# A change to a kernel

A Trainium2 kernel in Tile for eight cores. Each change is traced through the code before it is run; then its result is given, and at the end why.

## The inputs

From the reference program:

~~~python
kernel_name = 'mk_macaron_d1_jaxref_r4_628b62'
_drawn_inputs = setup_float32
def setup_float32(seed: int=0):
    np.random.seed(seed)
    _w = jnp.asarray
    def _L0_attn_setup():
        import jax, jax.numpy as jnp
        import numpy as np
        N_HEAD = 16
        EPS = 1e-05
        ROPE_BASE = 10000.0
        key = jax.random.key(0)
        ks = jax.random.split(key, 6)
        B, T, C = (2, 512, 256)
        s = 0.02
        return {'x': jax.random.normal(ks[0], (B, T, C), dtype=jnp.float32), 'wq': jax.random.normal(ks[1], (C, C), dtype=jnp.float32) * s, 'wk': jax.random.normal(ks[2], (C, C), dtype=jnp.float32) * s, 'wv': jax.random.normal(ks[3], (C, C), dtype=jnp.float32) * s, 'wproj': jax.random.normal(ks[4], (C, C), dtype=jnp.float32) * s, 'g_rms': jnp.ones((C // N_HEAD,), dtype=jnp.float32)}
    _L0_attn_in = _L0_attn_setup()
    def _L0_ffn_setup():
        import jax, jax.numpy as jnp
        import numpy as np
        D_MODEL = 256
        EXPERT_DIM = 1024
        N_EXPERTS = 8
        CAP_FACTOR = 0.5
        key = jax.random.key(0)
        ks = jax.random.split(key, 7)
        inp = {'input': jax.random.normal(ks[0], (4, 1024, D_MODEL), dtype=jnp.float32), 'w_switch': jax.random.normal(ks[1], (D_MODEL, N_EXPERTS), dtype=jnp.float32) * 0.02, 'b_switch': jnp.zeros((N_EXPERTS,), jnp.float32), 'w1': jax.random.normal(ks[2], (N_EXPERTS, D_MODEL, EXPERT_DIM), dtype=jnp.float32) * 0.02, 'b1': jnp.zeros((N_EXPERTS, EXPERT_DIM), jnp.float32), 'w2': jax.random.normal(ks[3], (N_EXPERTS, EXPERT_DIM, D_MODEL), dtype=jnp.float32) * 0.02, 'b2': jnp.zeros((N_EXPERTS, D_MODEL), jnp.float32)}
        return inp
    _L0_ffn_in = _L0_ffn_setup()
    _d = {'L0_attn_x': _L0_attn_in['x'], 'L0_attn_wq': _L0_attn_in['wq'], 'L0_attn_wk': _L0_attn_in['wk'], 'L0_attn_wv': _L0_attn_in['wv'], 'L0_attn_wproj': _L0_attn_in['wproj'], 'L0_attn_g_rms': _L0_attn_in['g_rms'], 'L0_ffn_w_switch': _L0_ffn_in['w_switch'], 'L0_ffn_b_switch': _L0_ffn_in['b_switch'], 'L0_ffn_w1': _L0_ffn_in['w1'], 'L0_ffn_b1': _L0_ffn_in['b1'], 'L0_ffn_w2': _L0_ffn_in['w2'], 'L0_ffn_b2': _L0_ffn_in['b2']}
    _x0 = _d['L0_attn_x']
    _d['L0_attn_x'] = jax.random.normal(jax.random.fold_in(jax.random.key(0), 1), (8, 1024, 256), dtype=_x0.dtype)
    del _x0
    return _d
def setup_float32(seed=0):
    import zlib
    import numpy as np
    out = dict(_drawn_inputs(seed))
    spreads = {'L0_attn_g_rms': (1.0, 0.6),
     'L0_ffn_b_switch': (0.0, 0.1),
     'L0_ffn_b1': (0.0, 0.1),
     'L0_ffn_b2': (0.0, 0.1)}
    factors = {'L0_attn_wq': 4.119, 'L0_attn_wk': 4.151, 'L0_attn_wv': 2.873}
    for name, (base, spread) in spreads.items():
        noise = np.random.default_rng([zlib.crc32(name.encode()), seed]).standard_normal(out[name].shape)
        drawn = base * np.exp(spread * noise) if base else spread * noise
        out[name] = jnp.asarray(drawn.astype(out[name].dtype))
    for name, factor in factors.items():
        out[name] = (out[name] * factor).astype(out[name].dtype)
    return out
def setup_inputs():
    return {k: jnp.asarray(v).astype(jnp.bfloat16) for k, v in setup_float32(0).items()}
~~~

## The kernel

This version passes the check below. Parts that the changes do not touch are left out, as marked.

~~~python
import numpy as np
import ml_dtypes
import concourse.tile as tile
import concourse.bass as bass
from concourse.libnrt import CoreAddress, logical_to_physical_core_id
from concourse.replica_groups import get_dma_mask_from_physical
from concourse import mybir
BF = mybir.dt.bfloat16
F32 = mybir.dt.float32
F16 = mybir.dt.float16
I32 = mybir.dt.int32
ACT = mybir.ActivationFunctionType
OP = mybir.AluOpType
AX = mybir.AxisListType
ET = mybir.EngineType
CH = 512
TOK = 1024
CAP = 512
EPS = 1e-5
SUM_MAX = 1e30
SUM_MIN = 1e-30
def input_shard_spec():
    return {"L0_attn_x": (("core_a", "core_b", "hbm"), None, None)}
# ... lines 24 to 26 left out
    def rb(a):
        u = a.astype(np.float32).view(np.uint32)
        u = ((u + 0x7FFF + ((u >> 16) & 1)) & 0xFFFF0000).astype(np.uint32)
        return u.view(np.float32)
# ... lines 31 to 37 left out
def kernel(tc, ins, outs):
# ... lines 39 to 43 left out
    tri = (p[:, None] < p[None, :]).astype(np.float32)
    blk16 = ((p[:, None] // 16) == (p[None, :] // 16)).astype(np.float32) / 16.0
    gsel = (p[:, None] == (p[None, :] % 16)).astype(np.float32)
    gswp = (p[:, None] == ((p[None, :] + 8) % 16)).astype(np.float32)
    bfc = np.concatenate([ident, tri, np.ones((128, 128), np.float32), blk16, gsel, gswp], axis=1)
    misc = np.zeros((128, 32), np.float32)
# ... lines 50 to 53 left out
    misc[:, 6:8] = -500.0 * (1.0 - misc[:, 4:6])
    misc[:, 8:16] = np.arange(8)[None, :]
    f32c = np.concatenate([ident, misc], axis=1)
    cos16, sin16 = _rope_tables()
    pidm = (np.arange(8)[None, :] < np.arange(8)[:, None]).astype(np.float32)
    t_bfc = nc.inline_tensor(bfc.astype(ml_dtypes.bfloat16), name="c_bf")
    t_f32 = nc.inline_tensor(f32c, name="c_f32")
    t_rope = nc.inline_tensor(np.tile(np.concatenate([cos16, sin16], axis=1), (8, 1)).astype(ml_dtypes.bfloat16), name="c_rope")
    t_pid = nc.inline_tensor(pidm, name="c_pid")
    from contextlib import ExitStack
    with ExitStack() as ctx:
        cp = ctx.enter_context(tc.tile_pool(name="const", bufs=1))
        wp = ctx.enter_context(tc.tile_pool(name="work", bufs=1))
        rp = ctx.enter_context(tc.tile_pool(name="rot", bufs=2))
        psum = {}
        def psum_pool(name, banks):
            if psum:
                psum["stack"].close()
            psum["stack"] = ExitStack()
            psum["pool"] = psum["stack"].enter_context(tc.tile_pool(name=name, bufs=1, space=bass.MemoryType.PSUM))
            psum["banks"] = banks
        psum_pool("psum_head", 8)
        def sbig():
            return psum["pool"].tile([128, 2, 512], F32, tag="s", bufs=2, name="s")
        def fps(dtype=F32, shape=(128, 512)):
            return psum["pool"].tile(list(shape), dtype, tag="f", bufs=psum["banks"], name="f")
        def ops():
            return psum["pool"].tile([128, 512], F32, tag="o", bufs=1, name="o")
        def xps(ex):
            return fps()[:]
        x_sb = cp.tile([128, 8, 256], BF, name="x_sb")
        cbf = cp.tile([128, 768], BF, name="cbf")
# ... lines 86 to 89 left out
        wsw = cp.tile([128, 2, 8], BF, name="wsw")
        nc.sync.dma_start(out=wsw[:], in_=ins["L0_ffn_w_switch"][:].rearrange("(k p) e -> p k e", p=128))
        cf = cp.tile([128, 160], F32, name="cf")
        nc.sync.dma_start(out=cf[:], in_=t_f32[:])
        bsw = cp.tile([128, 8], F32, name="bsw")
        nc.gpsimd.dma_start(out=bsw[:], in_=ins["L0_ffn_b_switch"][:].partition_broadcast(128))
        nc.scalar.preload_act_table_set("natural_log_exp_and_others")
        b2p = cp.tile([128, 256], BF, name="b2p")
        nc.gpsimd.memset(b2p[:], 0.0)
        nc.scalar.dma_start(out=b2p[0:8], in_=ins["L0_ffn_b2"][:, :])
        gz = cp.tile([128, 1], BF, name="gz")
        nc.gpsimd.memset(gz[:], 0.0)
        nc.scalar.dma_start(out=gz[0:16, :], in_=ins["L0_attn_g_rms"][:].rearrange("(d o) -> d o", o=1))
        fp = ctx.enter_context(tc.tile_pool(name="ffn", bufs=1))
        mid = ctx.enter_context(tc.tile_pool(name="mid", bufs=1))
        attention = ExitStack()
        ap = attention.enter_context(tc.tile_pool(name="att", bufs=1))
        qk = ap.tile([128, 2, 1024], BF, name="qk")
        kmt = ap.tile([128, 2, 2, 1024], BF, name="kmt")
        km = [kmt[:, i] for i in range(2)]
        va = ap.tile([128, 8, 16, 32], BF, name="va")
        early = ExitStack()
        ep = early.enter_context(tc.tile_pool(name="early", bufs=1))
        b1s = ep.tile([128, 1024], BF, name="b1s")
        nc.gpsimd.memset(b1s[:], 0.0)
        nc.scalar.dma_start(out=b1s[0:8], in_=ins["L0_ffn_b1"][:, :])
        w1 = cp.tile([128, 8, 2, 1024], BF, name="w1")
        w2 = cp.tile([128, 8, 8, 256], BF, name="w2")
        wnat = ep.tile([128, 4, 2, 256], BF, name="wnat")
        rope = cp.tile([128, 2048], BF, name="rope")
        for e in range(8):
            nc.sync.dma_start(out=w1[:, e], in_=ins["L0_ffn_w1"][e].rearrange("(k p) h -> p k h", p=128))
            nc.sync.dma_start(out=w2[:, e], in_=ins["L0_ffn_w2"][e].rearrange("(p m) d -> p m d", m=8))
            if e == 0:
                for i, nm in enumerate(("wq", "wk", "wv", "wproj")):
                    nc.sync.dma_start(out=wnat[:, i], in_=ins["L0_attn_" + nm][:].rearrange("(b p) c -> p b c", p=128))
                nc.sync.dma_start(out=rope[:], in_=t_rope[:])
        pid = nc.gpsimd.partition_id()
        pmask = cp.tile([1, 8], F32, name="pmask")
        nc.gpsimd.dma_start(out=pmask[:], in_=t_pid[bass.ds(pid, 1), :])
        identb, trib, onesb, blkb, gselb, gswpb = (cbf[:, i * 128:(i + 1) * 128] for i in range(6))
        identf = cf[:, 0:128]
# ... lines 132 to 135 left out
        epsc = cp.tile([128, 1], F32, name="epsc")
        nc.vector.memset(epsc[:], EPS)
        ones_w = cp.tile([128, 8], BF, name="ones_w")
        nc.vector.memset(ones_w[:], 1.0)
        onesh = cp.tile([128, 128], F16, name="onesh")
        nc.vector.memset(onesh[:], 1.0)
        onesf = cp.tile([128, 1], F32, name="onesf")
        nc.vector.memset(onesf[:], 1.0)
        ones1f = cp.tile([1, 128], F32, name="ones1f")
        nc.vector.memset(ones1f[:], 1.0)
        iotaT = cp.tile([128, CH], F16, name="iotaT")
        nc.gpsimd.iota(iotaT[:], [[1, CH]], base=0, channel_multiplier=0, allow_small_or_imprecise_dtypes=True)
        wswf = cp.tile([128, 2, 8], F32, name="wswf")
        nc.vector.tensor_copy(wswf[:], wsw[:])
# ... lines 150 to 152 left out
        csw = cp.tile([128, 8], F32, name="csw")
        nc.vector.tensor_copy(csw[:], pc[:, 0:8])
        def drain(gen):
            while True:
                try:
                    next(gen)
                except StopIteration as stop:
                    return stop.value
        def sorted_buffers(pool, pool1=None, xs0=None):
            d = dict(pool=pool)
            d["xs"] = ([xs0] if xs0 is not None else []) + [pool.tile([128, 2, 2 * CH], BF, name=f"xsc{c}") for c in range(xs0 is not None, 2)]
            d["pool1"] = pool1 = pool1 or pool
            d["perm"] = [(pool, "perm0"), (pool1, "perm1")] if xs0 is None else [(mid, "perm1"), (pool, "perm0")]
            d["ys"] = [(pool, pool1)[c].tile([128, 2, 2 * CH], BF, name=f"ysc{c}") for c in range(2)]
            d["ye"] = [pool.tile([128, 2, 2 * CH], BF, name=f"ye{i}") for i in range(2)]
            for t in d["ye"]:
                nc.gpsimd.memset(t[:], 0.0)
            for t in d["xs"][xs0 is not None:]:
                nc.vector.memset(t[:, :, CH:2 * CH], 0.0)
            return d
        buf_a = sorted_buffers(ep, mid)
        nc.gpsimd.memset(va[:], 1.0)
        xln = wp.tile([128, 8, 256], BF, name="xln")
        x1e = wp.tile([128, 8, 272], F32, name="x1")
        x2e = wp.tile([128, 8, 272], F32, name="x2")
        x1, x2 = x1e[:, :, 0:256], x2e[:, :, 0:256]
        nc.gpsimd.memset(x1e[:, :, 264:272], 0.0)
        b1c = cp.tile([128, 8, 8], F32, name="b1c")
        b2c = cp.tile([128, 2, 8], F32, name="b2c")
        wT = cp.tile([128, 3, 2, 256], BF, name="wT")
        wS = cp.tile([128, 2, 2, 256], BF, name="wS")
        wpT = cp.tile([128, 4, 272], BF, name="wpT")
        gcol = cp.tile([128, 2], F32, name="gcol")
        def bias_prep(wq):
            pb = fps(dtype=BF, shape=(128, 1024))
            for m in range(8):
                nc.tensor.transpose(pb[:, m * 128:(m + 1) * 128], b1s[:].rearrange("p (c m) -> p m c", m=8)[:, m, :], identb)
            nc.vector.tensor_copy(b1c[:], pb[:].rearrange("p (m c) -> p m c", c=128)[:, :, 0:8])
            pb = fps(dtype=BF, shape=(128, 256))
            for k in range(2):
                nc.tensor.transpose(pb[:, k * 128:(k + 1) * 128], b2p[:, k * 128:(k + 1) * 128], identb)
            nc.vector.tensor_copy(b2c[:], pb[:].rearrange("p (k c) -> p k c", c=128)[:, :, 0:8])
        def weight_prep(wq):
            for i in range(3):
                for kc in range(2):
# ... lines 198 to 201 left out
                    if i < 2:
                        v = wT[:, i, kc, :].rearrange("p (h t d) -> p h t d", t=2, d=8)
                        o = wS[:, i, kc, :].rearrange("p (h t d) -> p h t d", t=2, d=8)
                        nc.gpsimd.tensor_copy(o[:, :, 0, :], v[:, :, 1, :])
                        nc.gpsimd.tensor_copy(o[:, :, 1, :], v[:, :, 0, :])
            pg = fps()
            nc.tensor.matmul(pg[:, 0:1], lhsT=gselb, rhs=gz[:], start=True, stop=True)
# ... lines 209 to 212 left out
        wpp = ep.tile([128, 2, 4, 4, 32], BF, name="wpp")
        def spread_projection():
            nc.gpsimd.memset(wpp[:], 0.0)
            for ob in range(2):
                for a in range(2):
                    for b in range(2):
                        v = wnat[:, 3, ob, a * 128:(a + 1) * 128].rearrange("p (r b d) -> p r b d", b=2, d=16)
                        nc.gpsimd.tensor_copy(wpp[:, ob, a * 2 + b, :, 0:16], v[:, :, b, :])
        def projection_prep():
            for g in range(4):
# ... lines 223 to 236 left out
        def moments(src, nb):
            st = rp.tile([128, nb, 6], F32, tag="ln_st", name="ln_st", padded_shape=[128, 8, 6])
            mv = rp.tile([128, nb, 2], F32, tag="ln_mv", name="ln_mv", padded_shape=[128, 8, 2])
# ... lines 240 to 246 left out
            rstd = rp.tile([128, nb], F32, tag="ln_rstd", name="ln_rstd", padded_shape=[128, 8])
            lnv = rp.tile([128, nb], F32, tag="ln_lnv", name="ln_lnv", padded_shape=[128, 8])
            nc.scalar.activation(lnv[:], mv[:, :, 1], ACT.Ln, bias=epsc[:, 0:1])
            nc.scalar.activation(rstd[:], lnv[:], ACT.Exp, scale=-0.5)
            yield
            return mv, rstd
        def normal(src, nb, mv, rstd, out_bf, ex):
            if ex:
                nmr = rp.tile([128, nb], F32, tag="ln_nmr", name="ln_nmr", padded_shape=[128, 8])
                nc.vector.scalar_tensor_tensor(nmr[:], mv[:, :, 0], -1.0, rstd[:], op0=OP.mult, op1=OP.mult)
            for b in range(nb):
                if ex:
                    nc.scalar.activation(out_bf[:, b, :], src[:, b, :], ACT.Identity, bias=nmr[:, b:b + 1], scale=rstd[:, b:b + 1])
                else:
                    nc.vector.tensor_scalar(
                        out_bf[:, b, :], src[:, b, :], mv[:, b, 0:1], rstd[:, b:b + 1], op0=OP.subtract, op1=OP.mult)
            yield
        def products(src, c, exact_bf16, ex):
            dt = BF if exact_bf16 else F32
            pl = psum["pool"].tile([128, 32], F32, tag="f", bufs=psum["banks"], name="pl", padded_shape=[128, 512])
            w = wsw if exact_bf16 else wswf
            for h in range(0, 4, 2):
                xT = fp.tile([128, 512], dt, tag="xT", name="xT", bufs=2, padded_shape=[128, 1024 if exact_bf16 else 512])
                pt = fps(dtype=dt, shape=(128, 512))
                ptv = pt[:].rearrange("p (b k t) -> p b k t", b=2, k=2)
                for b in range(2):
                    for k in range(2):
                        nc.tensor.transpose(ptv[:, b, k, :], src[:, 4 * c + h + b, k * 128:(k + 1) * 128],
                                            identb if exact_bf16 else identf)
                (nc.scalar.copy if ex else nc.vector.tensor_copy)(xT[:], pt[:])
                yield
                for b in range(2):
# ... lines 279 to 281 left out
            yield
            return pl
        def logits(src, c, products_of, L, ex):
            nb, b0 = 4, 4 * c
            src, xl = src[:, b0:b0 + nb, :], xln[:, b0:b0 + nb, :]
            mv, rstd = yield from moments(src, nb)
            S = [128, nb, 8]
            def t8(nm, dtype=F32):
                return rp.tile(S, dtype, name=nm, bufs=2)
            l1 = t8("r_l1")
            nc.vector.tensor_tensor(l1[:], csw[:].unsqueeze(1).to_broadcast(S), mv[:, :, 0:1].to_broadcast(S), op=OP.mult)
            l2 = t8("r_l2")
            products_of(l2[:], l1[:])
            l3 = t8("r_l3")
            nc.vector.tensor_tensor(l3[:], l2[:], rstd[:].unsqueeze(2).to_broadcast(S), op=OP.mult)
            nc.vector.tensor_tensor(L[:, b0:b0 + nb, :], l3[:], bsw[:].unsqueeze(1).to_broadcast(S), op=OP.add)
            yield
            yield from normal(src, nb, mv, rstd, xl, ex)
        def less(pl):
            return lambda to, l1: nc.vector.tensor_tensor(to, pl[:].rearrange("p (b e) -> p b e", e=8), l1, op=OP.subtract)
        def both(src, c, exact_bf16, L, ex):
            pl = yield from products(src, c, exact_bf16, ex)
            yield from logits(src, c, less(pl), L, ex)
        hi, lo = xln[:, 0:4], xln[:, 4:8]
        def split(c):
            nc.gpsimd.tensor_copy(hi, x1[:, 4 * c:4 * c + 4, :])
            nc.gpsimd.tensor_tensor(lo, x1[:, 4 * c:4 * c + 4, :], hi, op=OP.subtract)
            yield
        def raw_products(c):
            xT = []
            for t in (hi, lo):
# ... lines 313 to 319 left out
                xT.append(fp.tile([128, 1024], BF, tag="xT", name="xT", bufs=2))
# ... lines 321 to 334 left out
        def second_logits(c, ex):
            t = x2e[:, 4 * c:4 * c + 4]
            def products_of(to, l1):
                nc.vector.tensor_tensor(to, t[:, :, 264:272], l1, op=OP.subtract)
                nc.vector.tensor_tensor(to, t[:, :, 256:264], to, op=OP.add)
            yield from logits(x2, c, products_of, Lb, ex)
        def routing(tag):
            return dict(oh=wp.tile([128, 8, 8], BF, name="oh" + tag), slot=wp.tile([128, 8], F32, name="slot" + tag),
                        off=wp.tile([128, 2, 2, 8], F32, name="off" + tag), ti=wp.tile([1, 32], I32, name="ti" + tag),
                        tot=wp.tile([128, 8], F32, name="tot" + tag))
        def route(r, L, c):
            S = [128, 4, 8]
            L, oh, slot, off, ti = L[:, 4 * c:4 * c + 4, :], r["oh"][:, 4 * c:4 * c + 4, :], r["slot"][:, 4 * c:4 * c + 4], r["off"], r["ti"]
            def t8(nm, dtype=F32, shape=S):
                return rp.tile(shape, dtype, name=nm, bufs=2)
# ... lines 350 to 353 left out
            cand = t8("r_cand")
            nc.vector.scalar_tensor_tensor(cand[:], lt[:], 64.0, iota8.unsqueeze(1).to_broadcast(S), op0=OP.mult, op1=OP.add)
            best = t8("r_best", shape=[128, 4])
            nc.vector.tensor_reduce(best[:], cand[:], axis=AX.X, op=OP.min)
# ... lines 358 to 372 left out
            s2 = t8("r_s2")
            nc.vector.tensor_tensor(s2[:], prv, oh, op=OP.mult)
            nc.vector.tensor_reduce(slot, s2[:], axis=AX.X, op=OP.add)
            nc.vector.tensor_copy(off[:, c], pr[:, 32:48].rearrange("p (i e) -> p i e", e=8))
            nc.vector.tensor_copy(ti[:, 8 + 8 * c:16 + 8 * c], off[0:1, c, 0, :])
            if c == 0:
                nc.vector.tensor_copy(ti[:, 24:32], off[0:1, 0, 1, :])
            else:
                nc.vector.tensor_tensor(r["tot"][:], off[:, 0, 1, :], off[:, 1, 1, :], op=OP.add)
                nc.vector.tensor_scalar(ti[:, 0:8], r["tot"][0:1, :], 1.0, float(CH), op0=OP.max, op1=OP.min)
            yield
        why = "counts of tokens, clamped to the chunk by the routing"
        def w1t(e, k, m):
            return w1[:, e, k, :].rearrange("p (c m) -> p m c", m=8)[:, m, :]
        def load_regs(ap, engines, lo, hi):
            return nc.values_load_multi_w_load_instructions(ap, engines=engines, min_val=lo, max_val=hi,
                                                            skip_runtime_bounds_check_because=why)[1]
        def counts(r):
            ti = r["ti"]
            wid = load_regs(ti[0:1, 0:8], (ET.DVE, ET.PE, ET.Activation), 1, CH)
            offs = [load_regs(ti[0:1, 8 + 8 * c:16 + 8 * c], (ET.DVE, ET.Pool), 0, CH) for c in range(2)]
            w0 = load_regs(ti[0:1, 24:32], (ET.DVE, ET.Pool), 0, CH)
            r["regs"] = wid, offs, w0
        def slot_diagonals(r, d, c):
            if c == 0:
                r["dg"] = d["pool"].tile([128, 8, 128], F16, name="dg", bufs=1)
            for b in range(4 * c, 4 * c + 4):
                nc.gpsimd.tensor_scalar(r["dg"][:, b, :], identf, r["slot"][:, b:b + 1], None, op0=OP.mult)
        def sort(r, d, c, ex):
            pool, tag = d["perm"][c]
            perm = pool.tile([128, 4, CH], BF, tag=tag, name="perm", bufs=1)
            for b in range(4):
                nc.vector.tensor_scalar(perm[:, b, :], iotaT[:], r["slot"][:, 4 * c + b:4 * c + b + 1], None, op0=OP.is_equal)
                if b % 2:
                    yield
            for k in range(2):
                ps = fps()
                for b in range(4):
                    nc.tensor.matmul(ps[:], lhsT=xln[:, 4 * c + b, k * 128:(k + 1) * 128], rhs=perm[:, b, :],
                                     start=(b == 0), stop=(b == 3))
                (nc.scalar.copy if k and ex else nc.vector.tensor_copy)(d["xs"][c][:, k, 0:CH], ps[:])
                yield
        def experts(r, d):
# ... lines 416 to 419 left out
            def set_shapes(e):
                s_pe, s_v, s_a = nc.tensor.shape_register(e), nc.vector.shape_register(e), nc.scalar.shape_register(e)
                nc.tensor.move_shape([s_pe], [[(1, wid[e])]])
                nc.vector.move_shape([s_v], [[(1, wid[e])]])
                if ex:
                    nc.scalar.move_shape([s_a], [[(1, wid[e])]])
                sh.append((s_pe, s_v, s_a))
            xes, hTs = {}, {}
            def gather(e):
                xe = xes[e] = pool.tile([128, 2, 2 * CH], BF, tag="xe", name="xe", bufs=2)
                nc.vector.tensor_copy(xe[:, :, 0:CH], xs[0][:, :, bass.ds(offs[0][e], CH)])
                nc.vector.tensor_copy(xe[:, :, bass.ds(w0[e], CH)], xs[1][:, :, bass.ds(offs[1][e], CH)])
            def stage1(e):
# ... lines 433 to 435 left out
                hT = hTs[e] = fp.tile([128, 8, CH], BF, tag="hT", name="hT", bufs=2)
                for m in range(8):
                    ph = xps(ex)
                    for k in range(2):
                        nc.tensor.matmul(ph[:, 0:CH].shape_from_register(s_pe), lhsT=w1t(e, k, m),
                                         rhs=xe[:, k, 0:CH].shape_from_register(s_pe), start=(k == 0), stop=(k == 1))
                    if ex and m != 6:
                        nc.scalar.activation(hT[:, m, :].shape_from_register(s_a), ph[:, 0:CH].shape_from_register(s_a),
                                             ACT.Relu, bias=b1c[:, m, e:e + 1])
                    else:
                        nc.vector.tensor_scalar(hT[:, m, :].shape_from_register(s_v), ph[:, 0:CH].shape_from_register(s_v),
                                                b1c[:, m, e:e + 1], 0.0, op0=OP.add, op1=OP.max)
                    if m % 4 == 3:
                        yield
            def stage2(e):
# ... lines 451 to 453 left out
                for dblk in range(2):
                    py = xps(ex)
                    for m in range(8):
                        nc.tensor.matmul(py[:, 0:CH].shape_from_register(s_pe),
                                         lhsT=w2[:, e, m, dblk * 128:(dblk + 1) * 128],
                                         rhs=hT[:, m, :].shape_from_register(s_pe), start=(m == 0), stop=(m == 7))
                    if ex and dblk == 0 and e % 2:
                        nc.scalar.activation(ye[:, dblk, 0:CH].shape_from_register(s_a), py[:, 0:CH].shape_from_register(s_a),
                                             ACT.Identity, bias=b2c[:, dblk, e:e + 1])
                    else:
                        nc.vector.tensor_scalar(ye[:, dblk, 0:CH].shape_from_register(s_v), py[:, 0:CH].shape_from_register(s_v),
                                                b2c[:, dblk, e:e + 1], None, op0=OP.add)
                    if dblk == 0:
                        yield
                (nc.gpsimd if e < 6 else nc.vector).tensor_copy(yo[0][:, :, bass.ds(offs[0][e], CH)], ye[:, :, 0:CH])
                nc.gpsimd.tensor_copy(yo[1][:, :, bass.ds(offs[1][e], CH)], ye[:, :, bass.ds(w0[e], CH)])
                yield
            gather(0)
            yield
            for e in range(9):
                if e < 7:
                    gather(e + 1)
                a = stage1(e) if e < 8 else iter(())
                b = stage2(e - 1) if e else iter(())
                next(a, None)
                next(b, None)
                yield
                next(a, None)
                next(b, None)
                yield
        def unsort_prep(r, d):
# ... lines 485 to 487 left out
            for c in range(2):
                psl = fps()
                nc.tensor.matmul(psl[:], lhsT=onesh[:], rhs=dg[:, 4 * c:4 * c + 4, :].rearrange("p b t -> p (b t)"), start=True, stop=True)
                srow = pool.tile([128, CH], F16, name="srow", bufs=1)
                nc.scalar.copy(srow[:], psl[:])
                yield
                permT = d["perm"][c][0].tile([128, 4, CH], BF, tag=d["perm"][c][1], name="permT", bufs=1)
                r["permT"].append(permT)
                for j in range(4):
                    nc.vector.tensor_scalar(permT[:, j, :], srow[:], pcol[j], None, op0=OP.is_equal)
                yield
        def unsort(r, d, c, emit, act):
            permT, yc, pool = r["permT"][c], d["ys"][c], d["pool"]
            ys = (pool, d["pool1"])[c].tile([128, 4, 256], BF, name="yst", tag=f"yst{c}", bufs=1)
            for h in range(0, 4, 2):
                pt = fps(dtype=BF, shape=(128, 2, 256))
                for j in range(2):
                    for k in range(2):
                        nc.tensor.transpose(pt[:, j, k * 128:(k + 1) * 128], yc[:, k, (h + j) * 128:(h + j + 1) * 128], identb)
                (nc.scalar.copy if act and h else nc.vector.tensor_copy)(ys[:, h:h + 2, :], pt[:])
            yield
            for b in range(4):
# ... lines 510 to 516 left out
        def send_counts(r, tag):
            every = wp.tile([1, 8, 8], F32, name="every" + tag)
            with tc.collective(replica_groups=[list(range(8))], shared_outs=[every[:]], sems=1) as cc:
                (recv,) = cc.sems
                cc.remote_dma_broadcast_einops(every[:], r["tot"][0:1, :], remote_sem=recv, repeat="R p f -> S p R f")
                yield
                cc.wait_inc(recv, 16, acquire=[every[:]])
            yield every
        def keep_half(r, every, tag):
            em = rp.tile([1, 8, 8], F32, name="em", bufs=1)
            nc.vector.tensor_tensor(em[:], every[:], pmask[:].unsqueeze(2).to_broadcast([1, 8, 8]), op=OP.mult)
            b0 = rp.tile([1, 8], F32, name="b0", bufs=1)
            nc.vector.tensor_reduce(b0[:], em[:].rearrange("p r e -> p e r"), axis=AX.X, op=OP.add)
            pb = fps()
            nc.tensor.matmul(pb[:, 0:8], lhsT=ones1f[:], rhs=b0[:], start=True, stop=True)
            base = rp.tile([128, 8], F32, name="base", bufs=1)
# ... lines 533 to 535 left out
            b2 = rp.tile([128, 2, 8], F32, name="bb", bufs=1)
            nc.vector.tensor_tensor(b2[:], base[:].unsqueeze(1).to_broadcast([128, 2, 8]), off[:, :, 0, :], op=OP.subtract)
            nc.vector.tensor_tensor(b2[:, 1, :], b2[:, 1, :], off[:, 0, 1, :], op=OP.add)
            k2 = rp.tile([128, 2, 4, 8], F32, name="k2", bufs=1)
            nc.vector.tensor_tensor(k2[:], r["oh"][:].rearrange("p (c b) e -> p c b e", c=2),
                                    b2[:].unsqueeze(2).to_broadcast([128, 2, 4, 8]), op=OP.mult)
            pos = rp.tile([128, 8], F32, name="pos", bufs=1)
            nc.vector.tensor_reduce(pos[:], k2[:].rearrange("p c b e -> p (c b) e"), axis=AX.X, op=OP.add)
            nc.vector.tensor_tensor(pos[:], pos[:], r["slot"][:], op=OP.add)
            hk = r["hk"] = wp.tile([128, 8], F32, name="hk" + tag)
            nc.vector.tensor_scalar(hk[:], pos[:], float(CAP), 0.5, op0=OP.is_lt, op1=OP.mult)
            yield
        bias_prep(ep)
        La = wp.tile([128, 8, 8], F32, name="La")
        ra = routing("a")
        pls = [drain(products(x_sb, c, True, True)) for c in range(2)]
        for c in range(2):
            drain(logits(x_sb, c, less(pls[c]), La, True))
            drain(route(ra, La, c))
        later = []
        phase = [0]
        busy = [0]
        def together(mains, *fills):
            fills = list(fills)
            left = len(fills)
            with tc.manual_schedule(engines={ET.PE, ET.DVE, ET.Activation, ET.Pool}):
                for main in mains:
                    phase[0] += 1
                    main, need = main if isinstance(main, tuple) else (main, 0)
                    while fills and left - len(fills) < need:
                        drain(fills.pop(0))
                    for _ in main:
                        if later:
                            later.pop(0)()
                        while fills:
                            try:
# ... lines 572 to 576 left out
                phase[0] += 1
                while later:
                    later.pop(0)()
                for f in fills:
                    drain(f)
        def delay(n):
            for _ in range(n):
                yield
# ... lines 585 to 591 left out
        def fill(r, d, tag, to, src, *more):
            sent = send_counts(r, tag)
            next(sent)
            yield from unsort_prep(r, d)
            for m in more:
                yield from m
            every = next(sent)
            drain(sent)
            yield
            yield from keep_half(r, every, tag)
            yield from skip_half(r, tag, to, src)
        def skip_half(r, tag, to, src):
            hd = wp.tile([128, 8], F32, name="hd" + tag)
            nc.vector.tensor_scalar(hd[:], r["hk"][:], -1.0, 0.5, op0=OP.mult, op1=OP.add)
            for g in range(8):
                nc.vector.scalar_tensor_tensor(to[:, g, :], xln[:, g, :], hd[:, g:g + 1], src[:, g, :], op0=OP.mult, op1=OP.add)
                if g % 2:
                    yield
        def emit1(g, py):
            nc.vector.scalar_tensor_tensor(x1[:, g, :], py, ra["hk"][:, g:g + 1], x1[:, g, :], op0=OP.mult, op1=OP.add)
        together([experts(ra, buf_a)], delay(1), fill(ra, buf_a, "a", x1, x_sb, projection_prep()))
        def inputs(hf, ex, xa, xaT):
            src = x1[:, 4 * hf:4 * hf + 4, :]
            mv, rstd = yield from moments(src, 4)
            if ex:
                yield from normal(src[:, 0:2], 2, mv[:, 0:2], rstd[:, 0:2], xa[:, 0:2], False)
                yield from normal(src[:, 2:4], 2, mv[:, 2:4], rstd[:, 2:4], xa[:, 2:4], True)
            else:
                yield from normal(src, 4, mv, rstd, xa, False)
            for k in range(2):
                pt = fps(dtype=BF)
                for b in range(4):
                    nc.tensor.transpose(pt[:, b * 128:(b + 1) * 128], xa[:, b, k * 128:(k + 1) * 128], identb)
                (nc.scalar.copy if ex and k else nc.vector.tensor_copy)(xaT[:, k, :], pt[:, 0:512])
                yield
        def heads(hf, i, a, xaT, temps, ex=False):
# ... lines 628 to 636 left out
            nc.scalar.activation(sq, p0[:, 0:512], ACT.Square)
            nc.vector.tensor_tensor(t1, p0[:, 0:512], rope[:, hf * 512:hf * 512 + 512], op=OP.mult)
            nc.vector.tensor_tensor(t2, p1[:, 0:512], rope[:, 1024 + hf * 512:1024 + hf * 512 + 512], op=OP.mult)
            yield 1
            pm = fps()[:]
            nc.tensor.matmul(pm[:, 0:512], lhsT=blkb, rhs=sq, start=True, stop=True)
            nc.scalar.activation(lnm, pm[:, 0:512], ACT.Ln, bias=epsc[:, 0:1])
            if ex and i:
                rrs = [rr, sq]
                for b in range(2):
                    nc.scalar.activation(rrs[b], lnm, ACT.Exp, scale=-0.5, bias=off_mask[b])
            else:
                nc.scalar.activation(rr, lnm, ACT.Exp, scale=-0.5)
            nc.vector.tensor_tensor(t1, t1, t2, op=OP.add)
            yield 1
            if i == 0:
                nc.vector.tensor_tensor(qk[:, a, hs], t1, rr, op=OP.mult)
            elif ex:
                for b in range(2):
                    nc.vector.tensor_tensor(km[b][:, a, hs], t1, rrs[b], op=OP.mult)
            else:
                for b in range(2):
                    nc.vector.scalar_tensor_tensor(km[b][:, a, hs], t1, par[b], rr, op0=OP.mult, op1=OP.mult)
            yield
        def values_of(hf, xaT):
            for kb in range(4):
                pv = fps()
                for kc in range(2):
                    nc.tensor.matmul(pv[:, 0:256], lhsT=xaT[:, kc, kb * 128:(kb + 1) * 128], rhs=wT[:, 2, kc, :],
                                     start=(kc == 0), stop=(kc == 1))
                nc.vector.tensor_copy(va[:, 4 * hf + kb, :, 0:16], pv[:, 0:256].rearrange("p (h d) -> p h d", d=16))
                if kb % 2:
                    yield 1
        def first_temps():
            g = fp.tile([128, 8, CH], BF, tag="hT", name="hT", bufs=2)
            ln = fp.tile([128, 512], F32, tag="xT", name="lnm", bufs=2)
            return g[:, 0], g[:, 1], g[:, 2], g[:, 3], ln[:]
        def temps():
            def t(nm, bufs=1):
                return ar.tile([128, 512], BF, name=nm, bufs=bufs)[:]
            return t("sq"), t("t1", 2), t("t2"), t("rr"), ar.tile([128, 512], F32, name="lnm", tag="dn")[:]
        first = x2e[:].rearrange("p b d -> p (b d)").bitcast(BF)[:, 0:4 * CH].rearrange("p (a c) -> p a c", c=CH)
        xa0, xaT0 = first[:, 0:2].rearrange("p a (b d) -> p (a b) d", d=256), first[:, 2:4]
        def qkv_second():
            xa = ar.tile([128, 4, 256], BF, name="xa")
            xaT = ar.tile([128, 2, 512], BF, name="xaT")
            yield from inputs(1, False, xa, xaT)
            for i in (1, 0):
                for a in range(2):
                    yield from heads(1, i, a, xaT, temps)
            yield from values_of(1, xaT)
        shuf = [16 + (i % 16) for i in range(32)]
        def attend(q0, nq, kbs, finish):
            per = 512 // nq
            units = [(g, s) for g in range(4) for s in range(0, len(kbs), per)]
            Ps, po = {}, {}
            def scores(u, rp2):
                g, s0 = u
                a, b = g // 2, g % 2
                if rp2 == 0:
                    Ps[u] = ar.tile([128, 4, 512], BF, name="P", tag="P", bufs=3)
                P = Ps[u]
                s = sbig()
                for j in range(2):
                    r = rp2 * 2 + j
                    sl = slice(32 * r, 32 * r + 32)
                    for i in range(per):
                        kb = kbs[s0 + i]
                        nc.tensor.matmul(s[:, j, i * nq:(i + 1) * nq], lhsT=km[b][sl, a, kb * 128:(kb + 1) * 128],
                                         rhs=qk[sl, a, q0:q0 + nq], start=True, stop=True, tile_position=(32 * r, 0))
                nc.scalar.activation(P[:, 2 * rp2:2 * rp2 + 2, :], s[:], ACT.Exp, scale=0.25)
            def values(u):
                g, s0 = u
                a, b = g // 2, g % 2
                if s0 == 0:
                    po[g] = ops()
                P = Ps.pop(u)
                for i in range(per):
                    kb = kbs[s0 + i]
                    for r in range(4):
                        h = 8 * a + 2 * r + b
                        nc.tensor.matmul(po[g][32 * r:32 * r + 32, 0:nq], lhsT=va[:, kb, h, :], rhs=P[:, r, i * nq:(i + 1) * nq],
                                         start=(s0 + i == 0), stop=(s0 + i == len(kbs) - 1), tile_position=(0, 32 * r))
                if s0 + per >= len(kbs):
                    finish(g, po.pop(g))
            for i, u in enumerate(units):
                scores(u, 0)
                yield
                scores(u, 1)
                if i:
                    values(units[i - 1])
                yield
            values(units[-1])
        def store_partial(g, po):
            nc.vector.tensor_copy(osum[:, g, :], po[:])
        yTs = {}
        def normalise(q0, nq, partial):
            def f(g, po):
                if g == 0:
                    yTs[q0] = fp.tile([128, 8, CH], BF, tag="hT", name="yT", bufs=2)
                yT = yTs[q0]
                osb = ar.tile([128, 512], F32, name="osb", tag="osb", bufs=2)
                if partial:
                    nc.vector.tensor_tensor(osb[:, 0:nq], po[:, 0:nq], osum[:, g, 0:nq], op=OP.add)
                else:
                    nc.vector.tensor_copy(osb[:, 0:nq], po[:, 0:nq])
                dn = ar.tile([128, 512], F32, name="dn", tag="dn")
                at = g + 4 * (q0 // 512)
                def extremes():
                    nc.vector.tensor_reduce(sums[:, 0, at:at + 1], dn[:, 0:nq], axis=AX.X, op=OP.max)
                    nc.vector.tensor_reduce(sums[:, 1, at:at + 1], dn[:, 0:nq], axis=AX.X, op=OP.min)
                if g == 3 and not partial:
                    ln = fp.tile([128, 512], F32, tag="xT", name="lns", bufs=2)
                    halves = [slice(i, i + 256) for i in range(0, nq, 256)]
                    for h in halves:
                        nc.vector.stream_shuffle(dn[:, h], osb[:, h], shuf)
                        nc.scalar.activation(ln[:, h], dn[:, h], ACT.Ln)
                        nc.scalar.activation(ln[:, h], ln[:, h], ACT.Exp, scale=-1.0)
                    extremes()
                    for h in halves:
                        nc.vector.tensor_tensor(yT[:, g, h], osb[:, h], ln[:, h], op=OP.mult)
                    return
                later.append(lambda: nc.vector.stream_shuffle(dn[:, 0:nq], osb[:, 0:nq], shuf))
                later.append(extremes)
                for i in range(0, nq, 128):
                    later.append(lambda i=i: nc.vector.reciprocal(dn[:, i:i + 128], dn[:, i:i + 128]))
                later.append(lambda: nc.vector.tensor_tensor(yT[:, g, 0:nq], osb[:, 0:nq], dn[:, 0:nq], op=OP.mult))
            return f
        def project(q0, nq, after):
            while phase[0] <= after or later:
                yield
            yT = yTs[q0]
            for tb in range(nq // 128):
                blk = q0 // 128 + tb
                pr = fps()
                for g in range(4):
                    nc.tensor.matmul(pr[:, 0:272], lhsT=yT[:, g, tb * 128:(tb + 1) * 128], rhs=wpT[:, g, :],
                                     start=(g == 0), stop=(g == 3))
                nc.vector.tensor_tensor(x2e[:, blk, :], pr[:, 0:272], x1e[:, blk, :], op=OP.add)
                yield 1
        drain(unsort(ra, buf_a, 0, emit1, True))
        drain(inputs(0, True, xa0, xaT0))
        for i in (1, 0):
            drain(heads(0, i, 0, xaT0, first_temps, True))
        early.close()
        ar = attention.enter_context(tc.tile_pool(name="attr", bufs=1))
        osum = fp.tile([128, 8, CH], BF, tag="hT", name="osum", bufs=2)
        sums = ar.tile([128, 2, 8], F32, name="sums")
        psum_pool("psum_att", 3)
        start = phase[0]
        Lb = wp.tile([128, 8, 8], F32, name="Lb")
        rb = routing("b")
        xs0 = buf_a["ys"][1]
        def early_sort(ex):
            yield from second_logits(0, ex)
            yield from route(rb, Lb, 0)
            nc.gpsimd.memset(xs0[:, :, CH:2 * CH], 0.0)
            yield from sort(rb, dict(xs=[xs0], perm=[(mid, "perm1")]), 0, ex)
        together([attend(0, 512, [0, 1, 2, 3], store_partial), (attend(0, 512, [4, 5, 6, 7], normalise(0, 512, True)), 6),
                  attend(512, 512, list(range(8)), normalise(512, 512, False))],
                 values_of(0, xaT0), heads(0, 1, 1, xaT0, temps), heads(0, 0, 1, xaT0, temps), unsort(ra, buf_a, 1, emit1, False), split(0), qkv_second(), raw_products(0), project(0, 512, start + 2), raw_products(1), early_sort(False))
        psum_pool("psum_tail", 8)
        drain(project(512, 512, 0))
        def with_maximum():
            yT = fp.tile([128, 8, CH], BF, tag="hT", name="yT", bufs=2)
            kv = fp.tile([128, 8, CH], BF, tag="hT", name="kv", bufs=2)
            ks = kv[:, 0:2].rearrange("p x c -> p (x c)")
            vs = kv[:, 4:6].rearrange("p x (y d) -> p (x y) d", d=128)
            qs = yT[:, 4, 0:128]
            with tc.For_i(0, 8) as blk:
                with tc.For_i(0, 2) as a, tc.For_i(0, 2) as b:
# ... lines 808 to 812 left out
                    for r in range(4):
                        sl = slice(32 * r, 32 * r + 32)
                        s2 = [fps(), fps()]
                        m = rp.tile([128, 3], F32, name="rowmax", bufs=2)
                        P = ar.tile([128, 4, 512], BF, name="P", tag="P", bufs=3)
                        PT = ar.tile([128, 4, 512], BF, name="P", tag="P", bufs=3)
# ... lines 819 to 823 left out
                        nc.vector.tensor_tensor(m[:, 2:3], m[:, 0:1], m[:, 1:2], op=OP.max)
                        nc.vector.tensor_scalar(m[:, 2:3], m[:, 2:3], -0.25, None, op0=OP.mult)
                        for i in range(2):
                            nc.scalar.activation(P[:, i, :], s2[i][:], ACT.Exp, scale=0.25, bias=m[:, 2:3])
# ... lines 828 to 834 left out
                    osb = ar.tile([128, 512], F32, name="osb", tag="osb", bufs=2)
                    dn = ar.tile([128, 512], F32, name="dn", tag="dn")
                    nc.vector.tensor_copy(osb[:, 0:128], po[:, 0:128])
                    nc.vector.stream_shuffle(dn[:, 0:128], osb[:, 0:128], shuf)
                    nc.vector.reciprocal(dn[:, 0:128], dn[:, 0:128])
                    nc.vector.tensor_tensor(yT[:].rearrange("p g t -> p (g t)")[:, bass.ds(a * 1024 + b * 512, 128)], osb[:, 0:128], dn[:, 0:128], op=OP.mult)
                pr = fps()
                for g in range(4):
                    nc.tensor.matmul(pr[:, 0:272], lhsT=yT[:, g, 0:128], rhs=wpT[:, g, :], start=(g == 0), stop=(g == 3))
                at = bass.ds(blk * 272, 272)
                nc.vector.tensor_tensor(x2e[:].rearrange("p b d -> p (b d)")[:, at], pr[:, 0:272], x1e[:].rearrange("p b d -> p (b d)")[:, at], op=OP.add)
        ext = rp.tile([128, 4], F32, name="ext", bufs=1)
        nc.vector.tensor_reduce(ext[:, 0:1], sums[:, 0, :], axis=AX.X, op=OP.max)
        nc.vector.tensor_reduce(ext[:, 1:2], sums[:, 1, :], axis=AX.X, op=OP.min)
        nc.vector.tensor_scalar(ext[:, 2:3], ext[:, 0:1], SUM_MAX, None, op0=OP.is_gt)
        nc.vector.scalar_tensor_tensor(ext[:, 3:4], ext[:, 1:2], SUM_MIN, ext[:, 2:3], op0=OP.is_lt, op1=OP.add)
        pe = fps()
        nc.tensor.matmul(pe[0:1, 0:1], lhsT=ext[:, 3:4], rhs=onesf[:], start=True, stop=True)
        unsafe = rp.tile([1, 1], I32, name="unsafe", bufs=1)
# ... lines 854 to 863 left out
        lp = ctx.enter_context(tc.tile_pool(name="late", bufs=1))
# ... lines 865 to 870 left out
        def emit2(g, z):
            nc.vector.scalar_tensor_tensor(x3[:, g, :], z, rb["hk"][:, g:g + 1], x2[:, g, :], op0=OP.mult, op1=OP.add)
        pid_s = nc.sync.partition_id()
        PIECE = 2
        pieces = 8 // PIECE
        allx = [x1e[:].rearrange("p b d -> p (b d)").bitcast(BF)[:, 0:4096].rearrange("p (r c) -> p r c", r=8)]
        allx += [lp.tile([128, 8, PIECE * 256], BF, name=f"allx{i}")[:] for i in range(1, pieces)]
        def assemble(cc, i):
            blocks = slice(PIECE * i, PIECE * (i + 1))
            mine = x3[:, blocks, :].rearrange("p b d -> p (b d)")
            for arm in tc.SwitchCoreId([ET.Pool], n=128):
                rank = arm.logical % 8
                first = arm.logical - rank
                def route_to(src, dst):
                    a, b = (logical_to_physical_core_id(c, arm.node_id_4) for c in (src, dst))
                    return CoreAddress.from_physical(b), get_dma_mask_from_physical(a, b)
                if rank:
                    to, mask = route_to(arm.logical, first)
                    cc.remote_dma(allx[i][:, rank, :], mine, remote_sem=cc.sems[i], pid=to.pnc, routing_id=to.rid, dma_engine_mask=mask)
                else:
                    if i == 0:
                        cc.wait_entry_barrier(synchronizes=allx)
                    n = sum(bin(route_to(first + r, first)[1]).count("1") for r in range(1, 8))
                    cc.wait_inc(cc.sems[i], n, acquire=[allx[i]])
            with tc.If(pid_s == 0):
                for r in range(8):
                    src = allx[i][:, r, :].rearrange("p (b d) -> p b d", d=256) if r else x3[:, blocks, :]
                    nc.sync.dma_start(out=out_d[r, PIECE * 128 * i:PIECE * 128 * (i + 1)].rearrange("(b p) d -> p b d", p=128), in_=src)
        together([experts(rb, buf_b)], delay(1), fill(rb, buf_b, "b", x2, x2))
        with tc.collective(replica_groups=[list(range(8))], shared_outs=allx, sems=pieces) as cc:
            for c in range(2):
                rest = unsort(rb, buf_b, c, emit2, True)
                next(rest)
                for i in range(pieces // 2):
                    for _ in range(PIECE):
                        next(rest, None)
                    assemble(cc, pieces // 2 * c + i)
                drain(rest)
        psum["stack"].close()
~~~

## The check

Each version is built for the chip and then run in the instruction-level simulator with its race detector on. The run must end, and the outputs must be finite and agree with the reference within bounds. A version can fail by a data race, a semaphore race, a deadlock, NaN or inf, wrong values, a read of memory that it has not written, or a refusal by the build. The simulator fills memory that was never written with NaN and refuses most reads of bytes that still belong to an earlier tile. Tile gives a tile its slot at its first write; tiles of one tag take their slots in the order in which the code first writes them, while other ready work may be reordered; a deadlock over slots is found when the kernel is built.

## Change 1, to the kernel above

~~~diff
--- before.py
+++ after.py
@@ -730,6 +730,7 @@
         def store_partial(g, po):
             nc.vector.tensor_copy(osum[:, g, :], po[:])
         yTs = {}
+        RECIPROCAL = 0x7EF311C7
         def normalise(q0, nq, partial):
             def f(g, po):
                 if g == 0:
@@ -741,6 +742,8 @@
                 else:
                     nc.vector.tensor_copy(osb[:, 0:nq], po[:, 0:nq])
                 dn = ar.tile([128, 512], F32, name="dn", tag="dn")
+                rz = ar.tile([128, 512], F32, name="rz")
+                rt = ar.tile([128, 512], F32, name="rt")
                 at = g + 4 * (q0 // 512)
                 def extremes():
                     nc.vector.tensor_reduce(sums[:, 0, at:at + 1], dn[:, 0:nq], axis=AX.X, op=OP.max)
@@ -758,6 +761,19 @@
                     return
                 later.append(lambda: nc.vector.stream_shuffle(dn[:, 0:nq], osb[:, 0:nq], shuf))
                 later.append(extremes)
+                if g % 2 == 0 and (partial or g == 0):
+                    x, z, t, y = dn[:, 0:nq], rz[:, 0:nq], rt[:, 0:nq], osb[:, 0:nq]
+                    def guess():
+                        nc.gpsimd.tensor_scalar(z.bitcast(I32), x.bitcast(I32), -1.0, float(RECIPROCAL), op0=OP.mult, op1=OP.add)
+                    def refine(two):
+                        nc.gpsimd.tensor_tensor(t, x, z, op=OP.mult)
+                        nc.gpsimd.tensor_scalar(t, t, two, -1.0, op0=OP.add, op1=OP.mult)
+                        nc.gpsimd.tensor_tensor(z, t, z, op=OP.mult)
+                    later.append(guess)
+                    for two in (-2.0,) * 3:
+                        later.append(lambda two=two: refine(two))
+                    later.append(lambda: nc.gpsimd.tensor_tensor(yT[:, g, 0:nq], y, z, op=OP.mult))
+                    return
                 for i in range(0, nq, 128):
                     later.append(lambda i=i: nc.vector.reciprocal(dn[:, i:i + 128], dn[:, i:i + 128]))
                 later.append(lambda: nc.vector.tensor_tensor(yT[:, g, 0:nq], osb[:, 0:nq], dn[:, 0:nq], op=OP.mult))
~~~

### Trace

1. The diff.
 - Hunk 1 adds the Python constant `RECIPROCAL = 0x7EF311C7`.
 - Hunk 2 adds `rz` and `rt`, F32 [128, 512], in pool `ar`, each under its own name as tag and with bufs=1. Both `tile()` calls run on every call of `f`.
 - Hunk 3 gives groups 0 and 2 of the partial call, and group 0 of the other, a Pool path. It takes a bit-trick guess into `rz`, three refinements through `rt`, and a product into `yT`. It touches `dn`, `osb`, `rz`, `rt` and `yT`, with no PSUM and no explicit semaphores.

2. Is the arithmetic right? `guess` computes bits(z) = 0x7EF311C7 - bits(x) through a multiply by -1.0 and an add. The Trainium skill's GPSIMD page says the ordinary elementwise path computes in fp32, so the integers are rounded. Near 2^31 one fp32 step is 128, so up to a few hundred low bits of a 23-bit mantissa are lost. That is a relative error below 1e-4 on a guess already about 5% off.
   For x = 1.0, bits are 1065353216 and the constant is 2129859015. The difference, 1064505799, reads as about 0.95. For x = 512, bits are 0x44000000 and the result 0x3AF311C7 is about 0.00185 against 0.00195. The result is positive and below 2^31 throughout, so the int32 write does not overflow.

3. Does `refine` converge? t = x*z, then (t + two) * -1.0 with two = -2.0 gives 2 - t, then z = t*z. Even an error of 0.12 would become 0.0144, then 2.1e-4, then 4e-8, with fp32 rounding on top. `yT` is BF, so this is far inside bf16 resolution. `two` is bound by the default argument in `lambda two=two`.

4. Can x be zero, negative or unwritten? `stream_shuffle(dn[:, 0:nq], osb[:, 0:nq], shuf)` is queued before `guess`. `shuf` takes rows 16 to 31 of each 32, which are the ones columns of `va` (`memset(va[:], 1.0)`; values go only to `0:16`). They hold sums of exponentials, hence positive. nq is 512, so every column of `dn` and `osb` is written. At `SUM_MAX` 1e30 (bits 0x7149F2CA) the guess is still a normal positive float, and outside the limits `unsafe` is computed from the same extremes. The left-out lines decide what follows from `unsafe`.

5. Do the extremes still see the raw sums? `later.append(extremes)` precedes the new branch, and this path never overwrites `dn`. `extremes` and the Pool refinements both only read `dn`.

6. Closures: does a later group replace x, z, t or y before the queued functions run? They are locals of one call of `f`, as are `g`, `yT`, `rz` and `rt`. Each call makes fresh cells, so queued lambdas of group 0 hold group 0's tiles.

7. Queue pacing. Before, a group queued shuffle, extremes, four reciprocals and one product: 7 entries. Now it is shuffle, extremes, guess, three refines and product: 2 + 1 + 3 + 1 = 7. The partial phase has 4 units per group and two yields each, so 8 yields against 7 entries. The last phase has 16 yields per group.
   Group 0's queue is therefore spent before `f` runs for group 1, and so on. The group 3 entries of the partial phase run in the first yields of the next phase, well ahead of its group 0 finish. `project` gates on `later` being empty, so it reads `yT` after the product in program order.

8. Slot `dn` (bufs=1): can the Pool hold it into a cycle? `dn` of group 1 is first written by DVE `stream_shuffle`, which now waits for Pool's third refine of group 0. That refine is earlier in code, and it needs only the shuffle of group 0 and earlier Pool work. The tag is shared with `lnm` in `temps`, where ACT feeds a DVE product. Could an `lnm` land amid a live `dn`?
   The second main carries need 6. The first six fills are values_of, two heads, unsort, split and qkv_second, all drained before the first `dn` appears. The remaining fills take no `lnm` from `temps` in the printed lines. No cycle arises.

9. Slots `rz` and `rt` (bufs=1): the owners that are ever written are partial group 0, partial group 2 and final group 0. Each one's last access is the Pool product or third refine, queued before the next one's `guess`. The odd groups' tiles, and those of final groups 2 and 3, are requested and never written; a slot is given at first write, so they claim none. `rt` is written in full by `tensor_tensor(t, x, z)` before `tensor_scalar(t, t, ...)` reads it, and `z` by `guess` before any refine.

10. Slot `osb` (bufs=2) and tag `hT` (bufs=2). `osb` of group 2 reuses group 0's slot; group 0's last reader is the Pool product, already emitted. `yT` of q0=0 is now first written by Pool, still after `osum` in code. `yT` of q0=512 takes a slot after the `osum` adds, the last of which is in partial group 3, before any final group 0 entry. The order of first writes is unchanged.

11. Do Pool and DVE race on `yT`, with groups 0 and 2 from Pool and 1 and 3 from DVE? They write disjoint `yT[:, g, ...]` rows, and `project`'s matmuls on PE depend on all of them; the dependency tracking generates those waits. Pool to Pool: the skill's GPSIMD page warns that cores are not synchronised across instructions, but these are tracked tile accesses, for which Tile adds the waits. DVE to Pool and back are tracked tile accesses. Contention for the shared port costs time only.

12. Operand rules. All Pool operands are SBUF; none is PSUM. The bitcast F32 to I32 keeps size and alignment at 4 bytes. The two-immediate form of `tensor_scalar` and the in-place update are elementwise. The BF output of a Pool `tensor_tensor` also appears in `split`.

13. Space. `ar` grows by 2 * 2048 = 4096 bytes per partition, from about 27 KiB (P 12288, osb 4096, dn 2048, xa and xaT 4096, temps 5120) to about 31 KiB. It opens after `early.close()`, at a place where `early` held roughly 45 KiB (xsc, ye, xe, ysc0, perm0, wnat and others). The growth stays inside what was freed.

14. Weighing. No step produced a fault. The riskiest new access is Pool's read of `dn` across several queue entries while one slot serves all groups. It is closed by the FIFO `later` with 7 entries against 8 yields, and by need 6 keeping `lnm` away. The remaining doubt is a builder check on the integer `tensor_scalar` or on never-written tiles. The forecast is a pass.

Verdict before the run: it passes the check (chance of passing: 86 in 100).

### Result

The version passed the check.

## Why change 1 passed

A near version deadlocked:

~~~text
concourse.bass_interp.DeadlockException: Deadlock detected!
Tile dn_2554 (needed by I-2558, InstStreamShuffle from kernel.py::755) is waiting for a slot of tag 'dn' (without tag= or offset=, a tile's tag is its name) of pool 'attr' (bufs=1); all of that tag's slots are held by dn_2437.
Tile f_2590 (needed by I-2591, InstMatmult from kernel.py::787) is waiting for a slot of tag 'f' (without tag= or offset=, a tile's tag is its name) of pool 'psum_att' (bufs=3); all of that tag's slots are held by f_2572, f_2578, f_2584.
If the tiles on a line above must be live at the same time, raise bufs= for their tag or give some of them another tag.
[cut]
~~~

From that version to this one:

~~~diff
--- before.py
+++ after.py
@@ -762,13 +762,15 @@
                 later.append(lambda: nc.vector.stream_shuffle(dn[:, 0:nq], osb[:, 0:nq], shuf))
                 later.append(extremes)
-                if partial or g < 2:
+                if g % 2 == 0 and (partial or g == 0):
                     x, z, t, y = dn[:, 0:nq], rz[:, 0:nq], rt[:, 0:nq], osb[:, 0:nq]
-                    later.append(lambda: nc.gpsimd.tensor_scalar(z.bitcast(I32), x.bitcast(I32), -1.0, float(RECIPROCAL), op0=OP.mult, op1=OP.add))
-                    for i in range(3):
-                        two = 2.0 if i else -2.0
-                        later.append(lambda: nc.gpsimd.tensor_tensor(t, x, z, op=OP.mult))
-                        later.append(lambda two=two: nc.gpsimd.tensor_scalar(t, t, two, None, op0=OP.add))
-                        later.append(lambda: nc.gpsimd.tensor_tensor(z, t, z, op=OP.mult))
-                    later.append(lambda: nc.gpsimd.tensor_scalar(z, z, -1.0, None, op0=OP.mult))
+                    def guess():
+                        nc.gpsimd.tensor_scalar(z.bitcast(I32), x.bitcast(I32), -1.0, float(RECIPROCAL), op0=OP.mult, op1=OP.add)
+                    def refine(two):
+                        nc.gpsimd.tensor_tensor(t, x, z, op=OP.mult)
+                        nc.gpsimd.tensor_scalar(t, t, two, -1.0, op0=OP.add, op1=OP.mult)
+                        nc.gpsimd.tensor_tensor(z, t, z, op=OP.mult)
+                    later.append(guess)
+                    for two in (-2.0,) * 3:
+                        later.append(lambda two=two: refine(two))
                     later.append(lambda: nc.gpsimd.tensor_tensor(yT[:, g, 0:nq], y, z, op=OP.mult))
                     return
~~~

The risk is the single `dn` slot (`tag="dn"`, bufs=1) together with the `later` queue, from which `together` pops one entry per yield. Final group 3 bypasses the queue: it runs `nc.vector.stream_shuffle(dn[:, h], osb[:, h], shuf)` inside `f`. Every queued reader of an older `dn` must already have been emitted by then.

Two parts of the diff cut the queue: `if g % 2 == 0 and (partial or g == 0):` sends fewer groups to the Pool path, and `refine` packs three instructions into one entry and takes in the negation that had an entry of its own. By the count, either alone would empty the queue before final group 3. Each queued group then costs 2+1+3+1 = 7 entries, as many as the reciprocal path (2+4+1). Between finishes there are 8, 8, 7 yields, then 17, 16, 16, 15, so the queue is empty each time.

The near version queued 2+1+9+1+1 = 14 entries for all partial groups and for final groups 0 and 1. Recounted, the backlog just after each finish is 14, 20, 26, 33, then 30, 28, 19. After 15 more yields 4 remain: three reciprocals and the product of group 2. They come after group 3's shuffle in code, yet that shuffle needs their slot. Counted through the hunks, line 755 of the message is that inline shuffle, so `dn_2554` is final group 3's and `dn_2437` group 2's. The `f` line is likely `project` blocked behind the stalled Vector queue.

That a slot is released only after every access of its tile is Tile's rule; the message shows only that the slot was still held.

On a chip. No chip run of this version is shown, and a pass in the simulator leaves that open.

The trace in hindsight. The forecast was right. Step 7 decided it, by counting queue entries against yields.

Step 7's "so 8 yields against 7 entries", repeated in step 14, is false for partial groups 2 to 3: only 7 yields lie between, exactly enough. "16 yields per group" is also false for final groups 2 to 3: 15.

Steps 7 and 8 never tested final group 3's inline shuffle, the place where the near version stopped; their conclusions still hold.

The result settles the builder doubt in step 14 about the integer `tensor_scalar` and the never-written tiles. Step 4 rested partly on left-out lines about `unsafe`. Step 13's 45 KiB for `early` recounts from the printed tiles, provided that `xe` and `srow` come from that pool, which left-out lines decide. Step 11's split, groups 0 and 2 from Pool, is false for the final call: there Pool writes group 0 alone.

To carry over. When work is moved into a queue popped once per yield, count entries per group against the yields between finishes. Then check that the queue is empty before any code that writes the same one-slot tag directly, bypassing the queue.
